# A change to a kernel

A Trainium2 kernel in raw Bass. Each change is traced through the code before it is run; then its result is given, and at the end why.

## The inputs

From the reference program:

~~~python
kernel_name = 'mk_adj_resnorm_d1_adj_256_c655f7'
_drawn_inputs = setup_inputs
def setup_inputs(seed: int = 0):
    np.random.seed(seed)
    _w = jnp.asarray
    def _rec_inputs():
        import jax
        import jax.numpy as jnp
        _gk = jax.random.key(seed)
        x = -0.0005207 + 1.001 * jax.random.normal(jax.random.fold_in(_gk, 1), (8, 2048, 256), jnp.float32)
        _a = jax.random.bernoulli(jax.random.fold_in(_gk, 2), 0.015625, (8, 2048, 2048))
        _a = jnp.logical_or(_a, jnp.swapaxes(_a, -1, -2))
        _a = jnp.logical_or(_a, jnp.eye(2048, dtype=bool))
        adj = _a.astype(jnp.int32)
        return x, adj
    x, adj = _rec_inputs()
    def _L0_gnn_setup():
        import jax, jax.numpy as jnp
        import numpy as np
        NEG_INF = -1000000000.0
        LRELU_ALPHA = 0.2
        key = jax.random.key(seed)
        k1, k2, k3, k4, k5 = jax.random.split(key, 5)
        B, N, Din, H, F = (8, 1024, 256, 4, 64)
        X = jax.random.normal(k1, (B, N, Din), dtype=jnp.float32)
        A = jax.random.randint(k2, (B, N, N), 0, 2).astype(jnp.int32)
        W = jax.random.normal(k3, (Din, H * F), dtype=jnp.float32) * np.sqrt(2.0 / (Din + H * F))
        a_src = jax.random.normal(k4, (H, F), dtype=jnp.float32) * np.sqrt(2.0 / (1 + F))
        a_dst = jax.random.normal(k5, (H, F), dtype=jnp.float32) * np.sqrt(2.0 / (1 + F))
        return {'X': X, 'A': A, 'W': W, 'a_src': a_src, 'a_dst': a_dst}
    _L0_gnn_all = _L0_gnn_setup()
    _L0_gnn_in = {k: v for k, v in _L0_gnn_all.items() if k in ('W', 'a_src', 'a_dst', )}
    del _L0_gnn_all
    return {
        "x": x,
        "adj": adj,
        "L0_gnn_W": _L0_gnn_in["W"],
        "L0_gnn_a_src": _L0_gnn_in["a_src"],
        "L0_gnn_a_dst": _L0_gnn_in["a_dst"],
    }
def setup_inputs(seed=0):
    import zlib
    import numpy as np
    out = dict(_drawn_inputs(seed))
    spreads = {}
    factors = {}
    for name, (base, spread) in spreads.items():
        noise = np.random.default_rng([zlib.crc32(name.encode()), seed]).standard_normal(out[name].shape)
        drawn = base * np.exp(spread * noise) if base else spread * noise
        out[name] = jnp.asarray(drawn.astype(out[name].dtype))
    for name, factor in factors.items():
        out[name] = (out[name] * factor).astype(out[name].dtype)
    return out
~~~

## The kernel

This version passes the check below.

~~~python
import numpy as np
import concourse.bass as bass
from concourse import mybir
from contextlib import ExitStack
F32, F16, BF16 = mybir.dt.float32, mybir.dt.float16, mybir.dt.bfloat16
F8, I32, U8 = mybir.dt.float8e4, mybir.dt.int32, mybir.dt.uint8
ALU, ACT, AX = mybir.AluOpType, mybir.ActivationFunctionType, mybir.AxisListType
ON_SCALAR = (4, 3, 3, 3)
def gat_resnorm(nc, x, adj, w, a_src, a_dst, out):
    B, N, D = x.shape
    H, F = a_src.shape
    P = 128
    NK = N // (2 * P)
    NJ = 2 * NK
    HALF = N // 2
    NI = HALF // P
    C = F + 1
    UB = 2 * H
    NCH = NK // 2
    NP = NI // 2
    DC = D // P
    WC = D + 2 * H
    SLOPE = 0.2
    ONE = 8
    BIG = float(2.0 ** 100)
    VSCALE = float(2.0 ** 14)
    TINY = float(2.0 ** -80)
    ONES = ONE * 0x01010101
    x_pairs = x.rearrange("b (k p e) d -> b k p e d", p=P, e=2)
    out_pairs = out.rearrange("b (k p e) d -> b k p e d", p=P, e=2)
    adj_tiles = adj.rearrange("b (t p) j -> (b t) p j", p=P)
    s_rows = nc.dram_tensor("s_rows", (B, H, N), F32).ap()
    ctx = ExitStack()
    with ctx:
        def sb(name, shape, dt):
            return ctx.enter_context(nc.sbuf_tensor(name, shape, dt))
        def pb(name, shape, dt):
            return ctx.enter_context(nc.psum_tensor(name, shape, dt))
        def sem(name):
            return ctx.enter_context(nc.semaphore(name))
        pos = sb("pos", [P, 2, NK, 2 * HALF], U8)
        neg = sb("neg", [P, 2, NK, 2 * HALF], U8)
        sign = sb("sign", [P, 2, 2, 2 * HALF], U8)
        adjT = sb("adjT", [P, 2, NK, 2 * HALF], U8)
        adj_in = sb("adj_in", [P, 2, N // 2], I32)
        adj_code = sb("adj_code", [P, 2, N], U8)
        values = sb("values", [P, H, NJ, 2, 2 * C], F16)
        wh = sb("wh", [P, NJ, H, C], F32)
        sd = sb("sd", [P, 2 * H, NK, 2], F32)
        s_bc = sb("s_bc", [P, 2, HALF], F32)
        x_in = sb("x_in", [P, 2, 2, D], F32)
        xT = sb("xT", [P, 2, DC, P], F32)
        w_aug = sb("w_aug", [P, DC, WC], F32)
        sums = sb("sums", [P, 2, 2, 2, 2 * C], F32)
        part = sb("part", [P, 2, 2, C], F32)
        row = sb("row", [P, NI, C], F32)
        heads = sb("heads", [P, 2, NI, H * F], F32)
        resid = sb("resid", [P, 2, 2, D], F32)
        expo = sb("expo", [P, 2, D], F32)
        scaled = sb("scaled", [P, NK, C], F32)
        wh_sum = sb("wh_sum", [P, 2, H, F], F32)
        mean_w = sb("mean_w", [P, P], F32)
        id32 = sb("id32", [P, P], F32)
        id16 = sb("id16", [P, P], BF16)
        ones = sb("ones", [P, NJ * H], F32)
        neg_d = sb("neg_d", [P, H, NK, 2], F32)
        big_d = sb("big_d", [P, H, NK, 2], F32)
        shifted = sb("shifted", [P, H, NJ], F32)
        above = sb("above", [P, 3, H, NJ], F32)
        edge = sb("edge", [P, 2, H, NJ], F32)
        edge_n = sb("edge_n", [P, 2, H, NJ], F32)
        alpha_next = sb("alpha_next", [P, 2, H, NJ], F32)
        alpha = sb("alpha", [P, 2, H, NJ], F32)
        fold_next = sb("fold_next", [P, H, C], F32)
        fold = sb("fold", [P, H, C], F32)
        small = sb("small", [P, 64], F32)
        top, top_all = small[:, 0:H + 1], small[:, 5:5 + H + 1]
        w_top = small[:, 10:14]
        recip, recip_w = small[:, 14:14 + NI], small[:, 22:22 + NI]
        stats = small[:, 30:42].rearrange("p (t n) -> p t n", t=2)
        moments = small[:, 42:46].rearrange("p (t n) -> p t n", t=2)
        var_eps, rstd, minus_half = small[:, 46:48], small[:, 48:50], small[:, 50:52]
        sT = x_in[0:H * NK, 0, 0, :].rearrange("p (n e) -> p n e", e=2)
        a_bc = values[:, 0, :, :, :].rearrange("p a b c -> p (a b c)").bitcast(F32)[:, 0:2 * H * F]
        a_prod = values[:, 1, :, :, :].rearrange("p a b c -> p (a b c)").bitcast(F32)[:, 0:H * F]
        acc = pb("acc", [P, 4, 512], F32)
        adj_ps = pb("adj_ps", [P, NK, P], BF16)
        wh_ps = pb("wh_ps", [P, 2, 512], F32)
        x_ps = pb("x_ps", [P, 512], F32)
        xT_ps = x_ps[:, :].rearrange("p (e c n) -> p e c n", e=2, c=DC)
        sT_ps = wh_ps[0:H * NK, 0, 0:2 * P].rearrange("p (e n) -> p e n", e=2)
        waits_passed = sem("waits_passed")
        w_loaded = sem("w_loaded")
        x_loaded = [sem(f"x_loaded{i}") for i in range(2)]
        s_loaded = [sem(f"s_loaded{i}") for i in range(2)]
        resid_loaded = [sem(f"resid_loaded{i}") for i in range(2)]
        adj_loaded = [sem(f"adj_loaded{i}") for i in range(2)]
        s_stored = sem("s_stored")
        out_stored = [sem(f"out_stored{i}") for i in range(2)]
        consts_made = sem("consts_made")
        waug_made = sem("waug_made")
        adj_coded = sem("adj_coded")
        adj_turned = sem("adj_turned")
        adj_kept = sem("adj_kept")
        x_turned = sem("x_turned")
        x_kept = sem("x_kept")
        wh_made = sem("wh_made")
        wh_kept = sem("wh_kept")
        s_turned = sem("s_turned")
        s_kept = sem("s_kept")
        d_flipped = sem("d_flipped")
        big_made = sem("big_made")
        scalar_signs = sem("scalar_signs")
        vector_signs = sem("vector_signs")
        masks_made = sem("masks_made")
        sums_made = sem("sums_made")
        sums_kept = sem("sums_kept")
        sums_read = sem("sums_read")
        part_steps = sem("part_steps")
        recip_made = sem("recip_made")
        heads_made = sem("heads_made")
        values_scaled = sem("values_scaled")
        highs_made = sem("highs_made")
        values_made = sem("values_made")
        tops_made = sem("tops_made")
        tops_shared = sem("tops_shared")
        factor_steps = sem("factor_steps")
        exps_made = sem("exps_made")
        wh_added = sem("wh_added")
        mean_made = sem("mean_made")
        fold_made = sem("fold_made")
        latched = sem("latched")
        wtop_latched = sem("wtop_latched")
        elu_exp = sem("elu_exp")
        norm_steps = sem("norm_steps")
        rstd_made = sem("rstd_made")
        out_made = sem("out_made")
        NCONST = 9
        LEAD = 2
        NF = 9
        NS = 7
        NADD = NJ // 2 - 1
        def wait(eng, s, value):
            if not isinstance(value, int) or value > 0:
                eng.wait_ge(s, value)
        def apart(eng):
            eng.sem_inc(waits_passed, 1)
        def batches(eng, body):
            body(0, True, False)
            with eng.Fori(1, B - 1) as b:
                body(b, False, False)
            body(B - 1, False, True)
        X_START = NI * 2 + NI // 2
        X_STEPS = 3 * NI
        def x_step(q):
            return q * (X_STEPS - 4) // (NK - 1)
        def x_pairs_at(k, t, later):
            return [q for q in range(NK) if x_step(q) + later == NI * k + t - X_START]
        V_START = NCH * (UB - 2) + 2
        def value_step_at(b, k, c, first, last):
            if k < H:
                n = NCH * (UB + k) + c - V_START
                return None if first or n >= 4 * H else (b, n // 4, n % 4)
            n = NCH * k + c - V_START
            return None if last or n < 0 else (b + 1, n // 4, n % 4)
        block = ctx.enter_context(nc.Block())
        @block.sync
        def _(sp):
            def load_x(b, q):
                wait(sp, x_turned, NK * b + q - 1)
                apart(sp)
                if q == 0:
                    wait(sp, s_stored, 16 * b)
                apart(sp)
                sp.dma_start(x_in[:, q % 2, :, :], x_pairs[b, q, :, :, :]).then_inc(x_loaded[q % 2], 16)
            def load_s(b, k):
                u = UB * b + k
                if k == 0:
                    wait(sp, s_stored, 16 * (b + 1))
                    apart(sp)
                wait(sp, scalar_signs, NCH * (u - 1))
                apart(sp)
                wait(sp, vector_signs, (4 * NCH - sum(ON_SCALAR)) * (u - 1))
                apart(sp)
                half, h = k // H, k % H
                sp.dma_start(s_bc[:, k % 2, :],
                             s_rows[b, h:h + 1, half * HALF:(half + 1) * HALF].to_broadcast([P, HALF])
                             ).then_inc(s_loaded[k % 2], 16)
            def store_s(b):
                wait(sp, s_kept, b + 1)
                apart(sp)
                sp.dma_start(s_rows[b, :, :].rearrange("h (k n) -> (h k) n", k=NK),
                             x_in[0:H * NK, 0, 0, :]).then_inc(s_stored, 16)
            def load_resid(b, k):
                wait(sp, out_stored[k % 2], 8 * (UB * b + k - k % 2))
                apart(sp)
                sp.dma_start(resid[:, k % 2, :, :], x_pairs[b, k, :, :, :]).then_inc(resid_loaded[k % 2], 16)
            def store_out(b, k):
                r = UB * b + k
                wait(sp, out_made, 2 * (r + 1))
                apart(sp)
                sp.dma_start(out_pairs[b, k, :, :, :], resid[:, k % 2, :, :]).then_inc(out_stored[k % 2], 16)
            for c in range(DC):
                sp.dma_start(w_aug[:, c, 0:D], w[c * P:(c + 1) * P, :]).then_inc(w_loaded, 16)
            for i, a in enumerate((a_src, a_dst)):
                sp.dma_start(a_bc[:, i * H * F:(i + 1) * H * F],
                             a.rearrange("(o h) f -> o (h f)", o=1).to_broadcast([P, H * F])
                             ).then_inc(w_loaded, 16)
            def load_adj(n, i):
                wait(sp, adj_coded, 2 * (n - 1) + i + 1)
                apart(sp)
                sp.dma_start(adj_in[:, i, :], adj_tiles[n, :, i * (N // 2):(i + 1) * (N // 2)]
                             ).then_inc(adj_loaded[i], 16)
            for q in range(NK):
                load_x(0, q)
                load_adj(q, 0)
                load_adj(q, 1)
            for n in range(NI, NI + 4):
                load_adj(n, 0)
                load_adj(n, 1)
            store_s(0)
            load_s(0, 0)
            load_s(0, 1)
            load_adj(NI + 4, 0)
            load_adj(NI + 4, 1)
            def slot(b, k, first, last):
                if k < UB - 2:
                    load_s(b, k + 2)
                elif not last:
                    load_s(b + 1, k + 2 - UB)
                if not (first and k < 5):
                    store_out(b if k >= 5 else b - 1, (k - 5) % UB)
                if not (first and k < 3):
                    load_resid(b if k >= 3 else b - 1, (k - 3) % UB)
                for i in range(4):
                    n = 2 * NI * b + 2 * k + NI + 5 + i // 2
                    if not last or 2 * NI * (B - 1) + 2 * k + NI + 5 + i // 2 < 2 * NI * B:
                        load_adj(n, i % 2)
                    if not last and i % 2:
                        for q in {(1, 1): (0,), (1, 3): (1,), (2, 3): (2, 3), (3, 1): (4,),
                                  (3, 3): (5,), (4, 1): (6, 7)}.get((k, i), ()):
                            load_x(b + 1, q)
                if k == UB - 3 and not last:
                    store_s(b + 1)
            def body(b, first, last):
                for k in range(UB):
                    slot(b, k, first, last)
            batches(sp, body)
            for k in range(3, UB):
                store_out(B - 1, k)
                if k + 2 < UB and k >= 3:
                    load_resid(B - 1, k + 2)
            for i in range(2):
                sp.wait_ge(out_stored[i], 16 * UB * B // 2)
        @block.gpsimd
        def _(pool):
            def scale_values(b, h, i):
                g, t0 = i // 2, (i % 2) * NK
                step = 4 * (H * b + h) + i
                if i == 0:
                    wait(pool, factor_steps, NF * (b + 1))
                wait(pool, values_made, step)
                pool.tensor_tensor(scaled[:, :, :], wh[:, t0:t0 + NK, h, :],
                                   edge_n[:, g, h, t0:t0 + NK].unsqueeze(2).to_broadcast([P, NK, C]),
                                   ALU.mult).then_inc(values_scaled, 1)
            def low_values(b, h, i):
                g, t0 = i // 2, (i % 2) * NK
                step = 4 * (H * b + h) + i
                wait(pool, highs_made, step + 1)
                pool.tensor_tensor(values[:, h, t0:t0 + NK, g, C:2 * C], scaled[:, :, :],
                                   values[:, h, t0:t0 + NK, g, 0:C], ALU.subtract).then_inc(values_made, 1)
            def share_tops(b):
                wait(pool, tops_made, 2 * (b + 1))
                apart(pool)
                pool.partition_all_reduce(top_all[:, :], top[:, :], P, bass.bass_isa.ReduceOp.max
                                          ).then_inc(tops_shared, 1)
            def add_wh(b, adds):
                for i in adds:
                    a = wh[:, 0:2, :, 0:F] if i == 0 else wh_sum[:, :, :, :]
                    wait(pool, wh_kept, 2 * (NK * b + i + 2))
                    if i == 0:
                        wait(pool, mean_made, b)
                    wait(pool, wh_added, NADD * b + i)
                    pool.tensor_tensor(wh_sum[:, :, :, :], a, wh[:, 2 * i + 2:2 * i + 4, :, 0:F],
                                       ALU.add).then_inc(wh_added, 1)
            def latch(b):
                wait(pool, heads_made, UB * b)
                wait(pool, exps_made, 4 * (b + 1))
                wait(pool, fold_made, b + 1)
                wait(pool, part_steps, 3 * NP * UB * b)
                apart(pool)
                pool.tensor_scalar(alpha[:, :, :, :], alpha_next[:, :, :, :], 1.0, 0.0, ALU.mult, ALU.add
                                   ).then_inc(latched, 1)
                pool.tensor_scalar(fold[:, :, :], fold_next[:, :, :], 1.0, 0.0, ALU.mult, ALU.add
                                   ).then_inc(latched, 1)
                wait(pool, latched, 2 * (b + 1))
            def epilogue(b, k, c):
                half, h, i = k // H, k % H, c % 2
                m = NP * (UB * b + k) + c
                t0 = half * NI + 2 * c
                s = sums[:, i, :, :, :]
                wait(pool, sums_kept, m + 1)
                wait(pool, part_steps, 3 * m)
                pool.tensor_tensor(part[:, :, :, :], s[:, :, :, 0:C], s[:, :, :, C:2 * C], ALU.add
                                   ).then_inc(sums_read, 1)
                wait(pool, sums_read, m + 1)
                al = alpha[:, :, h, t0:t0 + 2].rearrange("p g t -> p t g").unsqueeze(3)
                pool.tensor_tensor(part[:, :, :, :], part[:, :, :, :], al.to_broadcast([P, 2, 2, C]),
                                   ALU.mult).then_inc(part_steps, 1)
                wait(pool, part_steps, 3 * m + 1)
                r = row[:, 2 * c:2 * c + 2, :]
                pool.tensor_tensor(r, part[:, :, 0, :], part[:, :, 1, :], ALU.add).then_inc(part_steps, 1)
                wait(pool, part_steps, 3 * m + 2)
                pool.tensor_tensor(r, r, fold[:, h, :].unsqueeze(1).to_broadcast([P, 2, C]), ALU.add
                                   ).then_inc(part_steps, 1)
            def finish_heads(b, k):
                half, h = k // H, k % H
                u = UB * b + k
                wait(pool, recip_made, 2 * (u + 1))
                wait(pool, out_made, 2 * (UB * b + half * H - H))
                pool.tensor_tensor(heads[:, half, :, h * F:(h + 1) * F], row[:, :, 0:F],
                                   recip_w[:, :].unsqueeze(2).to_broadcast([P, NI, F]), ALU.mult
                                   ).then_inc(heads_made, 1)
                wait(pool, heads_made, u + 1)
            def inv_std(b, k):
                r = UB * b + k
                wait(pool, norm_steps, NS * (r + 1))
                pool.tensor_tensor(rstd[:, :], var_eps[:, :], minus_half[:, :], ALU.pow).then_inc(rstd_made, 1)
            for ident in (id32, id16):
                pool.memset(ident[:, :], 0.0).then_inc(consts_made, 1)
            pool.memset(mean_w[:, :], TINY / N).then_inc(consts_made, 1)
            pool.memset(minus_half[:, :], -0.5).then_inc(consts_made, 1)
            pool.memset(ones[:, :], 1.0).then_inc(consts_made, 1)
            pool.memset(fold_next[:, :, :], TINY).then_inc(consts_made, 1)
            pool.memset(wh[:, :, :, F:C], 1.0).then_inc(consts_made, 1)
            pool.wait_ge(consts_made, NCONST - 2)
            for ident in (id32, id16):
                pool.affine_select(out=ident[:, :], in_=ident[:, :], compare_op=ALU.not_equal, fill=1.0, base=0,
                                   pattern=[[-1, P]], channel_multiplier=1).then_inc(consts_made, 1)
            add_wh(0, range(NADD))
            share_tops(0)
            for h in range(H):
                for i in range(4):
                    scale_values(0, h, i)
                    low_values(0, h, i)
            def slot(b, k, first, last):
                if not (first and k == 0):
                    finish_heads(b if k else b - 1, (k - 1) % UB)
                if k == 0:
                    latch(b)
                for c in range(NP):
                    v = value_step_at(b, k, c, first, last)
                    if v:
                        scale_values(*v)
                    if k == UB - 3 and c == 3 and not last:
                        share_tops(b + 1)
                    epilogue(b, k, c)
                    if v:
                        low_values(*v)
                    if not last:
                        adds = {(4, 0): (0, 1, 2), (5, 0): (3, 4), (5, 3): (5,), (6, 0): (6,)}.get((k, c), ())
                        add_wh(b + 1, adds)
                if not (first and k < 4):
                    inv_std(b if k >= 4 else b - 1, (k - 4) % UB)
            def body(b, first, last):
                for k in range(UB):
                    slot(b, k, first, last)
            batches(pool, body)
            finish_heads(B - 1, UB - 1)
            for k in range(4, UB):
                inv_std(B - 1, k)
        @block.scalar
        def _(act):
            def keep_xT(b, q):
                wait(act, x_turned, NK * b + q + 1)
                wait(act, wh_made, NK * b + q)
                act.activation(xT[:, :, :, :], xT_ps, ACT.Copy).then_inc(x_kept, 1)
            def keep_wh(b, q):
                wait(act, wh_made, NK * b + q + 1)
                if q == 0:
                    wait(act, values_made, 4 * H * b)
                    wait(act, wh_added, NADD * b)
                    wait(act, factor_steps, NF * b)
                    wait(act, d_flipped, b)
                    wait(act, s_turned, b)
                act.activation(wh[:, 2 * q:2 * q + 2, :, 0:F],
                               wh_ps[:, :, 0:D].rearrange("p e (h f) -> p e h f", h=H), ACT.Copy
                               ).then_inc(wh_kept, 1)
                act.activation(sd[:, :, q, :], wh_ps[:, :, D:WC].rearrange("p e c -> p c e"), ACT.Copy
                               ).then_inc(wh_kept, 1)
            def factor_exps(b):
                def f(n):
                    wait(act, factor_steps, NF * b + n)
                wait(act, latched, 2 * b)
                f(4)
                act.activation(edge[:, 0, :, :], shifted[:, :, :], ACT.Exp).then_inc(exps_made, 1)
                act.activation(edge[:, 1, :, :], shifted[:, :, :], ACT.Exp, scale=SLOPE).then_inc(exps_made, 1)
                f(7)
                act.activation(alpha_next[:, 0, :, :], above[:, 1, :, :], ACT.Exp, scale=1 - SLOPE
                               ).then_inc(exps_made, 1)
                act.activation(alpha_next[:, 1, :, :], above[:, 2, :, :], ACT.Exp, scale=SLOPE - 1
                               ).then_inc(exps_made, 1)
            def make_big(b):
                wait(act, wh_kept, 2 * NK * (b + 1))
                wait(act, scalar_signs, NCH * UB * b)
                act.activation(big_d[:, :, :, :], sd[:, H:2 * H, :, :], ACT.Copy, scale=BIG).then_inc(big_made, 1)
                wait(act, big_made, b + 1)
            def signs(b, k, c):
                h = k % H
                m = NCH * (UB * b + k) + c
                if c == 0:
                    wait(act, s_loaded[k % 2], 8 * (UB * b + k - k % 2) + 16)
                wait(act, masks_made, 2 * (m - 1))
                apart(act)
                for i in range(ON_SCALAR[c]):
                    kk, e = i // 2, i % 2
                    a = act.activation(sign[:, c % 2, kk, e:2 * HALF:2].bitcast(F8), s_bc[:, k % 2, :], ACT.Relu,
                                       bias=big_d[:, h, 2 * c + kk, e:e + 1], scale=BIG, saturate=False)
                a.then_inc(scalar_signs, 1)
            def keep_sums(b, k, c):
                m = NP * (UB * b + k) + c
                bank = (2 * c) % 4
                wait(act, sums_made, m + 1)
                wait(act, sums_read, m - 1)
                act.activation(sums[:, c % 2, :, :, :].rearrange("p t g n -> p t (g n)"),
                               acc[:, bank:bank + 2, 0:4 * C], ACT.Copy).then_inc(sums_kept, 1)
            def elu_part(b, k):
                half, c, r = k // H, k % H, UB * b + k
                wait(act, heads_made, UB * b + (half + 1) * H)
                wait(act, norm_steps, NS * (r - 1) + 2)
                act.activation(expo[:, :, :], heads[:, half, 2 * c:2 * c + 2, :], ACT.Exp).then_inc(elu_exp, 1)
            def high_values(b, h, i):
                g, t0 = i // 2, (i % 2) * NK
                step = 4 * (H * b + h) + i
                wait(act, values_scaled, step + 1)
                if i == 0:
                    wait(act, sums_made, NP * (UB * b - H + h + 1))
                act.activation(values[:, h, t0:t0 + NK, g, 0:C], scaled[:, :, :], ACT.Copy).then_inc(highs_made, 1)
            for q in range(NK):
                keep_xT(0, q)
                keep_wh(0, q)
            make_big(0)
            factor_exps(0)
            for h in range(H):
                for i in range(4):
                    high_values(0, h, i)
                signs(0, 0, h)
            for c in range(LEAD):
                signs(0, 1, c)
            def slot(b, k, first, last):
                for c in range(NCH):
                    ahead = k + 1 + (c + LEAD) // NCH
                    if ahead == UB and c + LEAD == NCH and not last:
                        make_big(b + 1)
                    if ahead < UB:
                        signs(b, ahead, (c + LEAD) % NCH)
                    elif not last:
                        signs(b + 1, ahead - UB, (c + LEAD) % NCH)
                    if not last:
                        for t in (2 * c, 2 * c + 1):
                            for q in x_pairs_at(k, t, 3):
                                keep_wh(b + 1, q)
                            for q in x_pairs_at(k, t, 1):
                                keep_xT(b + 1, q)
                    v = value_step_at(b, k, c, first, last)
                    if v:
                        high_values(*v)
                    keep_sums(b, k, c)
                    if c == 0 and k == UB - 2 and not last:
                        factor_exps(b + 1)
                    if c == 2 and not (first and k < 4):
                        elu_part(b if k >= 4 else b - 1, (k - 4) % UB)
            def body(b, first, last):
                for k in range(UB):
                    slot(b, k, first, last)
            batches(act, body)
            for k in range(4, UB):
                elu_part(B - 1, k)
        @block.vector
        def _(dve):
            def code_adj(n, i, half):
                wait(dve, adj_loaded[half], 16 * (n + 1))
                if half == 0:
                    wait(dve, adj_turned, n - 1)
                dve.tensor_scalar(adj_code[:, i, half * (N // 2):(half + 1) * (N // 2)], adj_in[:, half, :],
                                  0.0, float(ONE - 1), ALU.is_gt, ALU.add).then_inc(adj_coded, 1)
            def keep_adj(n, g, half, t):
                wait(dve, adj_turned, n + 1)
                wait(dve, masks_made, 2 * NCH * H * (g - 1))
                dve.tensor_copy(adjT[:, half, :, 2 * t * P:2 * (t + 1) * P].bitcast(I32),
                                adj_ps[:, :, :].bitcast(I32)).then_inc(adj_kept, 1)
            def keep_s(b):
                wait(dve, s_turned, b + 1)
                wait(dve, x_turned, NK * (b + 1))
                dve.tensor_copy(sT.rearrange("p n e -> p e n"), sT_ps).then_inc(s_kept, 1)
            def tops(b):
                wait(dve, wh_kept, 2 * NK * (b + 1))
                wait(dve, tops_shared, b)
                dve.tensor_reduce(top[:, 0:H], sd[:, H:2 * H, :, :], AX.XY, ALU.max).then_inc(tops_made, 1)
                dve.tensor_reduce(top[:, H:H + 1], wh[:, :, :, 0:F], AX.XYZ, ALU.max,
                                  apply_absolute_value=True).then_inc(tops_made, 1)
            def factors(b):
                n = [0]
                def step(ins):
                    n[0] += 1
                    ins.then_inc(factor_steps, 1)
                    wait(dve, factor_steps, NF * b + n[0])
                s = sd[:, 0:H, :, :].rearrange("p h k e -> p h (k e)")
                d = sd[:, H:2 * H, :, :].rearrange("p h k e -> p h (k e)")
                D_bc = top_all[:, 0:H].unsqueeze(2).to_broadcast([P, H, NJ])
                wait(dve, tops_shared, b + 1)
                wait(dve, wtop_latched, b)
                step(dve.tensor_scalar(w_top[:, 0:1], top_all[:, H:H + 1], 1e-30, None, ALU.max))
                step(dve.reciprocal(w_top[:, 1:2], w_top[:, 0:1]))
                step(dve.tensor_scalar(w_top[:, 2:3], w_top[:, 1:2], VSCALE, None, ALU.mult))
                step(dve.tensor_tensor(shifted[:, :, :], d, D_bc, ALU.subtract))
                step(dve.tensor_tensor(above[:, 0, :, :], s, D_bc, ALU.add))
                step(dve.tensor_scalar(above[:, 1, :, :], above[:, 0, :, :], 0.0, None, ALU.min))
                step(dve.tensor_scalar(above[:, 2, :, :], above[:, 0, :, :], 0.0, None, ALU.max))
            def factors_end(b):
                dve.tensor_scalar(wh[:, :, :, F], ones[:, :].rearrange("p (j h) -> p j h", h=H), w_top[:, 0:1], None,
                                  ALU.mult).then_inc(factor_steps, 1)
                wait(dve, exps_made, 4 * b + 2)
                wait(dve, values_made, 4 * H * b)
                dve.tensor_scalar(edge_n[:, :, :, :], edge[:, :, :, :], w_top[:, 2:3], None, ALU.mult
                                  ).then_inc(factor_steps, 1)
            def make_fold(b):
                wait(dve, mean_made, b + 1)
                wait(dve, latched, 2 * b)
                dve.tensor_scalar(fold_next[:, :, 0:F], wh_ps[:, 1, 0:H * F].rearrange("p (h f) -> p h f", h=H),
                                  w_top[:, 1:2], None, ALU.mult).then_inc(fold_made, 1)
            def flip_d(b):
                wait(dve, vector_signs, (4 * NCH - sum(ON_SCALAR)) * UB * b)
                dve.tensor_scalar(neg_d[:, :, :, :], sd[:, H:2 * H, :, :], -1.0, None, ALU.mult
                                  ).then_inc(d_flipped, 1)
                wait(dve, d_flipped, b + 1)
            def signs(b, k, c):
                h = k % H
                m = NCH * (UB * b + k) + c
                if c == 0:
                    wait(dve, s_loaded[k % 2], 8 * (UB * b + k - k % 2) + 16)
                for i in range(ON_SCALAR[c], 4):
                    kk, e = i // 2, i % 2
                    wait(dve, masks_made, 2 * (m - 1))
                    dve.tensor_scalar(sign[:, c % 2, kk, e:2 * HALF:2], s_bc[:, k % 2, :],
                                      neg_d[:, h, 2 * c + kk, e:e + 1], float(ONE), ALU.is_gt, ALU.mult
                                      ).then_inc(vector_signs, 1)
            def masks(b, k, c):
                half, u = k // H, UB * b + k
                m = NCH * u + c
                per_unit = 4 * NCH - sum(ON_SCALAR)
                if c == 0:
                    wait(dve, adj_kept, NI * (2 * b + half + 1))
                    wait(dve, sums_made, NP * (u - 1))
                wait(dve, scalar_signs, m + 1)
                wait(dve, vector_signs, per_unit * u + sum(4 - n for n in ON_SCALAR[0:c + 1]))
                def words(t):
                    return t.rearrange("p k n -> p (k n)").bitcast(I32)
                sg = words(sign[:, c % 2, :, :])
                ad = words(adjT[:, half, 2 * c:2 * c + 2, :])
                dve.tensor_tensor(words(pos[:, k % 2, 2 * c:2 * c + 2, :]), sg, ad, ALU.bitwise_and
                                  ).then_inc(masks_made, 1)
                dve.scalar_tensor_tensor(words(neg[:, k % 2, 2 * c:2 * c + 2, :]), sg, ONES, ad,
                                         ALU.bitwise_xor, ALU.bitwise_and).then_inc(masks_made, 1)
            def make_recip(b, k):
                u = UB * b + k
                wait(dve, part_steps, 3 * NP * (u + 1))
                wait(dve, heads_made, u)
                dve.reciprocal(recip[:, :], row[:, :, F]).then_inc(recip_made, 1)
                wait(dve, recip_made, 2 * u + 1)
                dve.tensor_scalar(recip_w[:, :], recip[:, :], w_top[:, 3:4], None, ALU.mult).then_inc(recip_made, 1)
            def latch_top(b):
                wait(dve, factor_steps, NF * b + 1)
                wait(dve, recip_made, 2 * UB * b)
                dve.tensor_copy(w_top[:, 3:4], w_top[:, 0:1]).then_inc(wtop_latched, 1)
                wait(dve, wtop_latched, b + 1)
            def norm_start(b, k):
                half, c, i, r = k // H, k % H, k % 2, UB * b + k
                n = [0]
                def step(ins):
                    n[0] += 1
                    ins.then_inc(norm_steps, 1)
                wait(dve, elu_exp, r + 1)
                wait(dve, resid_loaded[i], 8 * (UB * b + k - i) + 16)
                res = resid[:, i, :, :]
                step(dve.scalar_tensor_tensor(expo[:, :, :], expo[:, :, :], 1.0, res, ALU.min, ALU.add))
                wait(dve, norm_steps, NS * r + 1)
                step(dve.scalar_tensor_tensor(res, heads[:, half, 2 * c:2 * c + 2, :], 0.0, expo[:, :, :],
                                              ALU.max, ALU.add))
                wait(dve, norm_steps, NS * r + 2)
                for t in range(2):
                    step(dve.bn_stats(stats[:, t, :], resid[:, i, t, :]))
                wait(dve, norm_steps, NS * r + 4)
                apart(dve)
                for t in range(2):
                    step(dve.bn_aggr(moments[:, t, :], stats[:, t, :]))
                wait(dve, norm_steps, NS * r + 6)
                wait(dve, rstd_made, r)
                step(dve.tensor_scalar(var_eps[:, :], moments[:, :, 1], 1e-5, None, ALU.add))
            def norm_end(b, k):
                i, r = k % 2, UB * b + k
                wait(dve, rstd_made, r + 1)
                for t in range(2):
                    dve.tensor_scalar(resid[:, i, t, :], resid[:, i, t, :], moments[:, t, 0:1], rstd[:, t:t + 1],
                                      ALU.subtract, ALU.mult).then_inc(out_made, 1)
                wait(dve, out_made, 2 * (r + 1))
            dve.wait_ge(w_loaded, 16 * (DC + 2))
            done = 0
            for c in range(DC):
                for i in range(2):
                    wait(dve, waug_made, done)
                    dve.tensor_tensor(a_prod, w_aug[:, c, 0:D], a_bc[:, i * D:(i + 1) * D], ALU.mult
                                      ).then_inc(waug_made, 1)
                    dve.wait_ge(waug_made, done + 1)
                    dve.tensor_reduce(w_aug[:, c, D + i * H:D + (i + 1) * H],
                                      a_prod.rearrange("p (h f) -> p h f", h=H), AX.X, ALU.add
                                      ).then_inc(waug_made, 1)
                    done += 2
            for n in range(NI):
                code_adj(n, n % 2, 0)
                code_adj(n, n % 2, 1)
                if n:
                    keep_adj(n - 1, 0, 0, n - 1)
            keep_adj(NI - 1, 0, 0, NI - 1)
            for n in range(NI, NI + 2):
                code_adj(n, n % 2, 0)
                code_adj(n, n % 2, 1)
            for n in range(NI, NI + 2):
                keep_adj(n, 1, 1, n - NI)
                code_adj(n + 2, n % 2, 0)
                code_adj(n + 2, n % 2, 1)
            keep_s(0)
            tops(0)
            flip_d(0)
            factors(0)
            factors_end(0)
            make_fold(0)
            for c in range(NCH):
                signs(0, 0, c)
                masks(0, 0, c)
            def slot(b, k, first, last):
                more = not (last and k == UB - 1)
                nb, nk = (b, k + 1) if k < UB - 1 else (b + 1, 0)
                turn = not last or k < H - 1
                code = not last or k < H - 2
                n0 = 2 * NI * b + 2 * k + NI + 2
                g = 2 * nb + nk // H + 1
                half, t0 = (nk // H + 1) % 2, 2 * (nk % H)
                if k == UB - 1 and more:
                    flip_d(nb)
                for c in range(NCH):
                    if more:
                        signs(nb, nk, c)
                        masks(nb, nk, c)
                    if c == 0 and not (first and k == 0):
                        make_recip(b if k else b - 1, (k - 1) % UB)
                    if c == 0 and k == 0:
                        latch_top(b)
                    if c == 0 and not (first and k < 5):
                        norm_end(b if k >= 5 else b - 1, (k - 5) % UB)
                    if c == 1 and turn:
                        keep_adj(n0, g, half, t0)
                    if c == 3 and not (first and k < 4):
                        norm_start(b if k >= 4 else b - 1, (k - 4) % UB)
                    if c == 3 and turn:
                        keep_adj(n0 + 1, g, half, t0 + 1)
                    if code:
                        code_adj(n0 + 2 + c // 2, c // 2, c % 2)
                    if k == UB - 3 and c == 2 and not last:
                        keep_s(b + 1)
                        tops(b + 1)
                    if k == UB - 2 and not last:
                        if c == 0:
                            factors(b + 1)
                        if c == 1:
                            factors_end(b + 1)
                        if c == 3:
                            make_fold(b + 1)
            def body(b, first, last):
                for k in range(UB):
                    slot(b, k, first, last)
            batches(dve, body)
            make_recip(B - 1, UB - 1)
            norm_end(B - 1, 3)
            for k in range(4, UB):
                norm_start(B - 1, k)
                norm_end(B - 1, k)
        @block.tensor
        def _(pe):
            def turn_adj(n, i):
                wait(pe, adj_coded, 2 * (n + 1))
                wait(pe, adj_kept, n)
                for kk in range(NK):
                    t = pe.transpose(adj_ps[:, kk, :],
                                     adj_code[:, i, 2 * P * kk:2 * P * (kk + 1)].bitcast(BF16), id16[:, :])
                t.then_inc(adj_turned, 1)
            def turn_x(b, q):
                wait(pe, x_loaded[q % 2], 16 * (NK // 2 * b + q // 2 + 1))
                wait(pe, x_kept, NK * b + q)
                for e in range(2):
                    for c in range(DC):
                        t = pe.transpose(xT_ps[:, e, c, :], x_in[:, q % 2, e, c * P:(c + 1) * P], id32[:, :])
                t.then_inc(x_turned, 1)
            def project(b, q):
                wait(pe, x_kept, NK * b + q + 1)
                wait(pe, wh_kept, 2 * (NK * b + q))
                if q == 0:
                    wait(pe, fold_made, b)
                for e in range(2):
                    for c in range(DC):
                        t = pe.matmul(wh_ps[:, e, 0:WC], xT[:, e, c, :], w_aug[:, c, :],
                                      start=(c == 0), stop=(c == DC - 1))
                t.then_inc(wh_made, 1)
            def turn_s(b):
                wait(pe, wh_kept, 2 * NK * (b + 1))
                for e in range(2):
                    t = pe.transpose(sT_ps[:, e, :], sd[:, 0:H, :, e].rearrange("p h k -> p (h k)"), id32[:, :])
                t.then_inc(s_turned, 1)
            def mean(b):
                wait(pe, wh_added, NADD * (b + 1))
                for t in range(2):
                    m = pe.matmul(wh_ps[:, 1, 0:H * F], mean_w[:, :], wh_sum[:, t, :, :].rearrange("p h f -> p (h f)"),
                                  start=(t == 0), stop=(t == 1))
                m.then_inc(mean_made, 1)
            def row_tile(b, k, t):
                h = k % H
                m = NP * (UB * b + k) + t // 2
                if t == 0:
                    wait(pe, masks_made, 2 * NCH * (UB * b + k + 1))
                    wait(pe, values_made, 4 * (H * b + h + 1))
                if t % 2 == 0:
                    wait(pe, sums_kept, m - 1)
                    apart(pe)
                for g, mask in enumerate((pos, neg)):
                    rows = mask[:, k % 2, :, :].rearrange("p k (q n r e) -> p k q r e n", n=P, r=2, e=2)
                    for j in range(NJ):
                        i = pe.matmul(acc[:, t % 4, 2 * C * g:2 * C * (g + 1)],
                                      rows[:, j // 2, t // 2, t % 2, j % 2, :].bitcast(F8),
                                      values[:, h, j, g, :], start=(j == 0), stop=(j == NJ - 1))
                if t % 2:
                    i.then_inc(sums_made, 1)
            pe.wait_ge(consts_made, NCONST)
            pe.wait_ge(waug_made, 4 * DC)
            for q in range(NK):
                turn_x(0, q)
                project(0, q)
                turn_adj(q, q % 2)
            for n in range(NI, NI + 2):
                turn_adj(n, n % 2)
            turn_s(0)
            mean(0)
            def slot(b, k, first, last):
                for t in range(NI):
                    if not last:
                        for q in x_pairs_at(k, t, 2):
                            project(b + 1, q)
                        for q in x_pairs_at(k, t, 0):
                            turn_x(b + 1, q)
                    if t == 5 and k == UB - 3 and not last:
                        turn_s(b + 1)
                    if t == 3 and k == UB - 2 and not last:
                        mean(b + 1)
                    row_tile(b, k, t)
                    if t in (2, 5) and (not last or k < H - 1):
                        n = 2 * NI * b + 2 * k + NI + 2 + (t == 5)
                        turn_adj(n, int(t == 5))
            def body(b, first, last):
                for k in range(UB):
                    slot(b, k, first, last)
            batches(pe, body)
_INS = ['x', 'adj', 'L0_gnn_W', 'L0_gnn_a_src', 'L0_gnn_a_dst']
def kernel(**inputs):
    import numpy as _np
    import concourse.bacc as _bacc
    from concourse import mybir as _mybir
    from concourse.bass_utils import run_bass_kernel_spmd as _run
    nc = _bacc.Bacc("TRN2", target_bir_lowering=False, num_devices=1, dynamic_dma_scratch_size=2048)
    arrays, args = {}, []
    for name in _INS:
        a = _np.ascontiguousarray(inputs[name])
        arrays[f"in_{name}_dram"] = a
        args.append(nc.dram_tensor(f"in_{name}_dram", a.shape, _mybir.dt.from_np(a.dtype), kind="ExternalInput").ap())
    shape = inputs['x'].shape
    args.append(nc.dram_tensor("out_0_dram", shape, _mybir.dt.float32, kind="ExternalOutput").ap())
    gat_resnorm(nc, *args)
    r = _run(nc, [arrays], core_ids=[0])
    return r.results[0]["out_0_dram"]
~~~

## The check

Each version is built for the chip and then run in the instruction-level simulator with its race detector on. The run must end, and the outputs must be finite and agree with the reference within bounds. A version can fail by a data race, a semaphore race, a deadlock, NaN or inf, wrong values, a read of memory that it has not written, or a refusal by the build. The simulator fills memory that was never written with NaN and refuses most reads of bytes that still belong to an earlier tile.

## Change 1, to the kernel above

~~~diff
--- before.py
+++ after.py
@@ -150,10 +150,9 @@
             with eng.Fori(1, B - 1) as b:
                 body(b, False, False)
             body(B - 1, False, True)
-        X_START = NI * 2 + NI // 2
-        X_STEPS = 3 * NI
+        X_START = NI * 2 + 2
         def x_step(q):
-            return q * (X_STEPS - 4) // (NK - 1)
+            return 3 * q
         def x_pairs_at(k, t, later):
             return [q for q in range(NK) if x_step(q) + later == NI * k + t - X_START]
         V_START = NCH * (UB - 2) + 2
@@ -237,8 +236,8 @@
                     if not last or 2 * NI * (B - 1) + 2 * k + NI + 5 + i // 2 < 2 * NI * B:
                         load_adj(n, i % 2)
                     if not last and i % 2:
-                        for q in {(1, 1): (0,), (1, 3): (1,), (2, 3): (2, 3), (3, 1): (4,),
-                                  (3, 3): (5,), (4, 1): (6, 7)}.get((k, i), ()):
+                        for q in {(1, 1): (0,), (1, 3): (1,), (2, 1): (2,), (2, 3): (3,), (3, 1): (4,),
+                                  (3, 3): (5,), (4, 1): (6,), (4, 3): (7,)}.get((k, i), ()):
                             load_x(b + 1, q)
                 if k == UB - 3 and not last:
                     store_s(b + 1)
@@ -449,6 +448,12 @@
                 signs(0, 1, c)
             def slot(b, k, first, last):
                 for c in range(NCH):
+                    if not last:
+                        for t in (2 * c, 2 * c + 1):
+                            for q in x_pairs_at(k, t, 4):
+                                keep_wh(b + 1, q)
+                            for q in x_pairs_at(k, t, 1):
+                                keep_xT(b + 1, q)
                     ahead = k + 1 + (c + LEAD) // NCH
                     if ahead == UB and c + LEAD == NCH and not last:
                         make_big(b + 1)
@@ -456,12 +461,6 @@
                         signs(b, ahead, (c + LEAD) % NCH)
                     elif not last:
                         signs(b + 1, ahead - UB, (c + LEAD) % NCH)
-                    if not last:
-                        for t in (2 * c, 2 * c + 1):
-                            for q in x_pairs_at(k, t, 3):
-                                keep_wh(b + 1, q)
-                            for q in x_pairs_at(k, t, 1):
-                                keep_xT(b + 1, q)
                     v = value_step_at(b, k, c, first, last)
                     if v:
                         high_values(*v)
@@ -628,7 +627,8 @@
             for n in range(NI, NI + 2):
                 keep_adj(n, 1, 1, n - NI)
                 code_adj(n + 2, n % 2, 0)
-                code_adj(n + 2, n % 2, 1)
+                if n == NI:
+                    code_adj(n + 2, n % 2, 1)
             keep_s(0)
             tops(0)
             flip_d(0)
@@ -664,8 +664,10 @@
                         norm_start(b if k >= 4 else b - 1, (k - 4) % UB)
                     if c == 3 and turn:
                         keep_adj(n0 + 1, g, half, t0 + 1)
-                    if code:
-                        code_adj(n0 + 2 + c // 2, c // 2, c % 2)
+                    if c == 0 and turn:
+                        code_adj(n0 + 1, 1, 1)
+                    elif c and code:
+                        code_adj(n0 + 2 + c // 3, c // 3, int(c == 2))
                     if k == UB - 3 and c == 2 and not last:
                         keep_s(b + 1)
                         tops(b + 1)
@@ -752,7 +754,7 @@
             def slot(b, k, first, last):
                 for t in range(NI):
                     if not last:
-                        for q in x_pairs_at(k, t, 2):
+                        for q in x_pairs_at(k, t, 3):
                             project(b + 1, q)
                         for q in x_pairs_at(k, t, 0):
                             turn_x(b + 1, q)
~~~

### Trace

1. The diff, hunk by hunk.
- Schedule helpers: X_START goes from 20 to 18, and x_step(q) from 0,2,5,8,11,14,17,20 to 3q. These place turn_x, keep_xT, project and keep_wh.
- SP slot table: x loads move to (k,i) = (1,1),(1,3),(2,1),(2,3),(3,1),(3,3),(4,1),(4,3) for q=0..7. Touches x_in, x_loaded and x_turned.
- ScalarE slot: the keep_wh/keep_xT block moves ahead of make_big and signs; keep_wh's offset is now 4. Touches xT, wh, sd and wh_ps.
- VectorE prologue: code_adj(11, 1, 1) is dropped, because the second half is coded only when n == NI.
- VectorE slot: c=0 codes the second half of n0+1; c=1 and c=2 code both halves of n0+2; c=3 codes the first half of n0+3. Touches adj_in, adj_code and adj_coded.
- TensorE slot: project moves to offset 3.

2. Constants: NK=8, NJ=16, NI=8, UB=8, NCH=4, NP=4. With tick = 8k+t, turn_x(q) falls at 18+3q: 18, 21, 24, 27, 30, 33, 36, 39. project(q) falls at 21+3q, the same tick as turn_x(q+1) and ahead of it. On ScalarE keep_xT(q) is at 19+3q and keep_wh(q) at 22+3q, so keep_wh(q) and keep_xT(q+1) share a tick. project(7) is at 42 and keep_wh(7) at 43 (k=5, t=3); turn_s comes at k=5, t=5. The sequence still fits before turn_s.

3. Does the new project/turn_x/keep order break the xT and wh_ps hand-off? project(q) waits `x_kept >= NK*b+q+1`, keep_xT(q+1) waits `wh_made >= NK*b+q+1`, turn_x(q+1) waits `x_kept >= NK*b+q+1`, project(q+1) waits `wh_kept >= 2*(NK*b+q+1)`. Each overwrite of x_ps, xT and wh_ps stands behind its reader's count. These are closed by the waits, whatever the ticks.

4. Can ScalarE now stall by doing the keeps before signs? Take slot 3, c=0: tick 25 needs TensorE tick 24, that is project(1) and turn_x(2). Before tick 24 TensorE needs masks of unit 2 only. At the start of slot 3 ScalarE has issued signs for unit 3 and for unit 4's chunks 0 and 1, so nothing TensorE needs sits behind the keep. At c=3, tick 31 needs tick 30; the row tiles through tick 29 ask for `sums_kept` of pairs through ticks 24-25, which c=0 has given. This closes as long as x_in is loaded for each turn_x.

5. Coding order after the change, b=0. The prologue codes n=0..10 whole and the first half of 11. n0 = 2k+10. Slot 0: c=0 codes (11, half 1); c=1 (12,0); c=2 (12,1); c=3 (13,0). Slot 1 c=0 codes (13,1). The count stays in sequence and no half is skipped. In slot k, (2k+13, 0) is coded at c=3, and (2k+13, 1) only at c=0 of slot k+1. Formerly both were coded in slot k.

6. The effect on SP. In slot k the loads are n = 2k+13 for i=0,1 and 2k+14 for i=2,3, each behind `wait(sp, adj_coded, 2 * (n - 1) + i + 1)`. So the i=3 load waits for the coding of (2k+13, 1), in VectorE's slot k+1, c=0. Any load_x listed under (k,3) is issued after that load_adj, since SP runs its statements in order. The x loads q=1, 3, 5, 7 therefore sit behind VectorE's slot 2, 3, 4 and 5 openings respectively.

7. What stands before code_adj at c=0 in VectorE's slot k+1? `signs(nb, nk, c)`, then `masks(nb, nk, c)` with nk = k+2, then make_recip of unit k, then norm_end. In masks, c=0: `wait(dve, sums_made, NP * (u - 1))` with u = k+2, hence all four pairs of unit k. make_recip also waits `part_steps` of the whole of unit k. So VectorE reaches that code_adj only after TensorE finishes row_tile(k, 7), tick 8k+7.

8. Question: does any turn_x at or before tick 8k+7 depend on the load under (k,3)?
- q=1 under (1,3): needs tick 15 finished; turn_x(1) is at 21. Closed.
- q=3 under (2,3): needs tick 23; turn_x(3) is at 27. Closed.
- q=5 under (3,3): needs tick 31; turn_x(5) is at 33. Closed.
- q=7 under (4,3): needs tick 39; turn_x(7) is at tick 39 itself, k=4, t=7.

9. The last case by hand, b=0, k=4. In TensorE's slot 4, t=7, x_pairs_at(4, 7, 0) asks x_step(q) = 39-18 = 21, so q=7. The loop runs `turn_x(b + 1, q)` before `row_tile(b, k, t)`. turn_x(1,7) waits x_loaded[1] >= 16*(4+3+1) = 128, which includes load_x(1,7). SP issues load_x(1,7) at (4,3), after load_adj(22, 1), which waits adj_coded >= 2*21+2 = 44, i.e. (21, half 1). VectorE codes that in slot 5, c=0 (n0+1 = 21), after masks(0, 6, 0), which waits sums_made >= 4*5 = 20. The 20th increment comes from row_tile(0,4,7), behind turn_x(1,7) on TensorE.

10. Could another increment open the cycle? sums_made is raised only by row_tile at odd t, adj_coded only by code_adj, and x_loaded[1] only by load_x of odd q. After tick 37's tile sums_made stands at 19. After slot 4 c=3 adj_coded stands at 43, one short. x_loaded[1] then holds 4 loads of batch 0 and q=1, 3, 5 of batch 1, which is 112. All three are short by one event, and each event waits on the next.

11. Other places, briefly. The even loads sit under (k,1), behind coded (2k+12, 1) at c=2 of slot k. Load 6 needs slot 4 c=2, whose masks(5,2) uses signs from ScalarE slot 4 c=0; ticks 32 and 33 have no keep, so it is free before tick 36. The re-timed code_adj writes keep their adj_loaded and adj_turned waits. No new operand form appears.

12. Weighing: memory hand-offs stay behind their counts, so no race is met before slot 4 of the first batch. There TensorE, SP and VectorE wait in a ring: turn_x(1,7) on load_x(1,7), that on code_adj(21, half 1), that on masks(0,6,0), and that on row_tile(0,4,7). The ring depends on no timing; batch 0 is not `last`, so it is met on every schedule. The forecast is a hang.

Verdict before the run: it deadlocks (chance of passing: 2 in 100).

### Result

The version deadlocked.

~~~text
DeadlockException: Deadlock detected!
simulate(): machine quiescent with 5 timeline(s) still parked — deadlock:
  Core 0: PE waits for SP, SP waits for DVE, DVE waits for PE.
  The program has branches, so an instruction said to be still to come may never run.
  Core 0: PE is stuck at I-8382 (EventSemaphore, just before kernel.py:704): x_loaded1 (Sem103) is 112 and must be >= 128. SP I-294 (DMACopy, kernel.py:174) would add 16, but comes 4 instructions after I-289, where SP is stuck; 4 more instructions would add to it.
  Core 0: SP is stuck at I-289 (EventSemaphore, just before kernel.py:211): adj_coded (Sem115) is 43 and must be >= 44. DVE I-4902 (TensorScalarPtr, kernel.py:484) would add 1, but comes 9 instructions after I-4889, where DVE is stuck; 52 more instructions would add to it.
  Core 0: DVE is stuck at I-4889 (EventSemaphore, just before kernel.py:560): sums_made (Sem129) is 19 and must be >= 20. PE I-8418 (Matmult, kernel.py:739) would add 1, but comes 36 instructions after I-8382, where PE is stuck; 76 more instructions would add to it.
  Core 0: PL is stuck at I-1503 (EventSemaphore, just before kernel.py:303): sums_kept (Sem130) is 19 and must be >= 20. ACT I-3308 (Activation, kernel.py:424) would add 1, but comes 1 instruction after I-3307, where ACT is stuck; 76 more instructions would add to it.
  Core 0: ACT is stuck at I-3307 (EventSemaphore, just before kernel.py:424): sums_made (Sem129) is 19 and must be >= 20. PE I-8418 (Matmult, kernel.py:739) would add 1, but comes 36 instructions after I-8382, where PE is stuck; 76 more instructions would add to it.
~~~

## Trying a fix

Steps 8 and 9 found this ring. PE lacks the last 16 of `x_loaded1` (112 of 128), SP has `adj_coded` 43 of 44, and DVE has `sums_made` 19 of 20. The cure is to issue `load_x` of q=7 before the (4,3) `load_adj`: place it beside q=6 under (4,1).

~~~diff
--- before.py
+++ after.py
@@ -238,5 +238,5 @@
                     if not last and i % 2:
                         for q in {(1, 1): (0,), (1, 3): (1,), (2, 1): (2,), (2, 3): (3,), (3, 1): (4,),
-                                  (3, 3): (5,), (4, 1): (6,), (4, 3): (7,)}.get((k, i), ()):
+                                  (3, 3): (5,), (4, 1): (6, 7)}.get((k, i), ()):
                             load_x(b + 1, q)
                 if k == UB - 3 and not last:
~~~

Load 7 now follows only the coding of (20, half 1) in VectorE's slot 4, c=2, and turn_x(5) at tick 33; neither needs tick 39. The `x_turned` wait still guards the buffer and separates the increments of `x_loaded[1]`. Loads 1, 3 and 5 keep slack behind their late coding. The remaining risk is a second ring in the re-timed keeps or late `load_s`, but the waits recounted there all point to earlier work. Chance of passing: 91 in 100.

The patched version passed the check.

The run confirms that nothing else in the change fails the check, though no run tested its other hunks alone; the patched version was not run on a chip. The patch cures the ring and gives up only the separate place of q=7. Load 7 does not follow "only" those two events: SP's slot 4 also holds `load_s`, behind `wait(sp, scalar_signs, NCH * (u - 1))`. By the same reading, coding `(21, 1)` in slot 4 again would also open this ring; no run tested that.

## Why change 1 failed

The rule comes from the code: a queue runs its statements in order, so a load stands behind every wait that its queue meets before it. Before the change `(21, 1)` was coded in slot 4 and q=7 was listed at `(4, 1)`. No timing breaks the ring, so a chip would hang too; the Trainium skill's page on debugging hangs names unsatisfiable semaphore waits as a cause. Not run on a chip.

The trace in hindsight. The forecast was right. Step 9 decided it, with step 7 supplying the wait on `sums_made` ahead of `code_adj` and step 8 narrowing the odd loads to q=7. The result settles the question of step 10, whether another increment could open the ring: none did. It also bears out step 4 as far as the run went, since ScalarE stopped at the `keep_sums` wait on `sums_made`, not at a moved keep. The hand-offs of step 3 past slot 4 of the first batch were first run in the patched version, which passed.

To carry over. When work on one queue is moved later, list every statement on the loading queue that stands behind a wait for it, and check that none feeds an instruction which the moved work itself must wait for.
